# A change to a kernel

A Trainium2 kernel in Tile for eight cores. Each change is traced through the code before it is run; then its result is given, and at the end why.

## The inputs

From the reference program:

~~~python
kernel_name = 'mk_macaron_d1_jaxref_r8_966a44'
_drawn_inputs = setup_float32
def setup_float32(seed: int=0):
    np.random.seed(seed)
    _w = jnp.asarray
    def _L0_attn_setup():
        import jax, jax.numpy as jnp
        import numpy as np
        HIDDEN = 256
        KEY_DIM = 256
        NUM_HEADS = 16
        EPS = 1e-05
        def rms_norm(x, w, eps=EPS):
            ms = jnp.mean(x * x, axis=-1, keepdims=True)
            return x * jax.lax.rsqrt(ms + eps) * w
        key = jax.random.key(0)
        ks = jax.random.split(key, 6)
        bound = 1.0 / np.sqrt(HIDDEN)
        x = jax.random.normal(ks[0], (2, 256, HIDDEN), dtype=jnp.float32)
        rms_w = jnp.ones((HIDDEN,), dtype=jnp.float32)
        Wq = jax.random.uniform(ks[1], (HIDDEN, KEY_DIM), jnp.float32, -bound, bound)
        Wk = jax.random.uniform(ks[2], (HIDDEN, KEY_DIM), jnp.float32, -bound, bound)
        Wv = jax.random.uniform(ks[3], (HIDDEN, KEY_DIM), jnp.float32, -bound, bound)
        Wo = jax.random.uniform(ks[4], (KEY_DIM, HIDDEN), jnp.float32, -bound, bound)
        return {'x': x, 'rms_w': rms_w, 'Wq': Wq, 'Wk': Wk, 'Wv': Wv, 'Wo': Wo}
    _L0_attn_in = _L0_attn_setup()
    def _L0_ffn_setup():
        import jax, jax.numpy as jnp
        import numpy as np
        B, S, D, FF, E = (4, 256, 256, 1024, 2)
        key = jax.random.key(0)
        k0, k1, k2, k3, k4 = jax.random.split(key, 5)
        s = 0.02
        return {'hidden_states': jax.random.normal(k0, (B, S, D), jnp.float32), 'gate_w': jax.random.normal(k1, (E, D), jnp.float32) * s, 'w_gate': jax.random.normal(k2, (E, FF, D), jnp.float32) * s, 'w_up': jax.random.normal(k3, (E, FF, D), jnp.float32) * s, 'w_down': jax.random.normal(k4, (E, D, FF), jnp.float32) * s}
    _L0_ffn_in = _L0_ffn_setup()
    _d = {'L0_attn_x': _L0_attn_in['x'], 'L0_attn_rms_w': _L0_attn_in['rms_w'], 'L0_attn_Wq': _L0_attn_in['Wq'], 'L0_attn_Wk': _L0_attn_in['Wk'], 'L0_attn_Wv': _L0_attn_in['Wv'], 'L0_attn_Wo': _L0_attn_in['Wo'], 'L0_ffn_gate_w': _L0_ffn_in['gate_w'], 'L0_ffn_w_gate': _L0_ffn_in['w_gate'], 'L0_ffn_w_up': _L0_ffn_in['w_up'], 'L0_ffn_w_down': _L0_ffn_in['w_down']}
    _x0 = _d['L0_attn_x']
    _d['L0_attn_x'] = jax.random.normal(jax.random.fold_in(jax.random.key(0), 1), (8, 512, 256), dtype=_x0.dtype)
    del _x0
    return _d
def setup_float32(seed=0):
    import zlib
    import numpy as np
    out = dict(_drawn_inputs(seed))
    spreads = {'L0_attn_rms_w': (1.0, 0.6)}
    factors = {'L0_attn_Wq': 8.0,
     'L0_attn_Wk': 8.0,
     'L0_attn_Wv': 2.836,
     'L0_attn_Wo': 2.777,
     'L0_ffn_gate_w': 5.196,
     'L0_ffn_w_gate': 3.817,
     'L0_ffn_w_up': 3.774,
     'L0_ffn_w_down': 3.773}
    for name, (base, spread) in spreads.items():
        noise = np.random.default_rng([zlib.crc32(name.encode()), seed]).standard_normal(out[name].shape)
        drawn = base * np.exp(spread * noise) if base else spread * noise
        out[name] = jnp.asarray(drawn.astype(out[name].dtype))
    for name, factor in factors.items():
        out[name] = (out[name] * factor).astype(out[name].dtype)
    return out
def setup_inputs():
    return {k: jnp.asarray(v).astype(jnp.bfloat16) for k, v in setup_float32(0).items()}
~~~

## The kernel

This version passes the check below.

~~~python
import numpy as np
import concourse.bass as bass
import concourse.tile as tile
from concourse import mybir
from contextlib import ExitStack
BF = mybir.dt.bfloat16
F32 = mybir.dt.float32
FH = mybir.dt.float16
ALU = mybir.AluOpType
ACTF = mybir.ActivationFunctionType
ET = mybir.EngineType
SHIFT = 20.0
def input_shard_spec():
    return {"L0_attn_x": (("core_a", "core_b", "hbm"), None, None)}
def kernel(tc, ins, outs):
    nc = tc.nc
    x_d = ins["L0_attn_x"]
    out = outs[0]
    with ExitStack() as st:
        P = st.enter_context(tc.sbuf_pool(name="persist", bufs=1))
        W = st.enter_context(tc.sbuf_pool(name="work", bufs=2))
        PF = st.enter_context(tc.psum_pool(name="pf", bufs=2))
        PSC = st.enter_context(tc.psum_pool(name="psc", bufs=2))
        PM = st.enter_context(tc.psum_pool(name="pm", bufs=1))
        def ptile(shape, dt, name):
            return P.tile(shape, dt, name=name, tag=name)
        x_bf = ptile([128, 4, 256], BF, "x_bf")
        x_src = x_d[0].rearrange("(i p) d -> p i d", p=128)
        gw = ptile([128, 2, 256], BF, "gw")
        wT = {}
        for kind in ("g", "u"):
            for e in range(2):
                wT[kind, e] = ptile([128, 2, 1024], BF, f"wT{kind}{e}")
        wdT = ptile([128, 8, 2, 256], BF, "wdT")
        nc.sync.dma_start(out=x_bf[:, 0:2], in_=x_src[:, 0:2])
        nc.scalar.dma_start(out=gw[:], in_=ins["L0_ffn_gate_w"][:, :].flatten().unsqueeze(0).broadcast_to([128, 512]).rearrange("p (e d) -> p e d", e=2))
        QUEUES = (nc.sync, nc.sync)
        for ff in (slice(0, 512), slice(512, 1024)):
            for e in range(2):
                QUEUES[e].dma_start_transpose(out=wT["g", e][:, :, ff], in_=ins["L0_ffn_w_gate"][e, ff, :])
            if ff.start == 0:
                nc.sync.dma_start(out=x_bf[:, 2:4], in_=x_src[:, 2:4])
        for e in range(2):
            QUEUES[e].dma_start_transpose(out=wT["u", e][:], in_=ins["L0_ffn_w_up"][e])
        for e in range(2):
            QUEUES[e].dma_start_transpose(out=wdT[:, :, e, :], in_=ins["L0_ffn_w_down"][e])
        wraw = ptile([128, 3, 2, 256], BF, "wraw")
        wo = ptile([128, 2, 256], BF, "wo")
        for j, nm in enumerate(("L0_attn_Wq", "L0_attn_Wk", "L0_attn_Wv")):
            nc.sync.dma_start(out=wraw[:, j], in_=ins[nm][:, :].rearrange("(c p) n -> p c n", p=128))
        nc.sync.dma_start(out=wo[:], in_=ins["L0_attn_Wo"][:, :].rearrange("(c p) n -> p c n", p=128))
        rw_bf = ptile([128, 2], BF, "rw_bf")
        nc.scalar.dma_start(out=rw_bf[:], in_=ins["L0_attn_rms_w"][:].rearrange("(c p) -> p c", p=128))
        ident = ptile([128, 128], BF, "ident")
        identh = ptile([128, 128], FH, "identh")
        pm = ptile([128, 2], F32, "pm")
        gd = ptile([128, 256], F32, "gd")
        mhalf = ptile([128, 2], F32, "mhalf")
        nshift = ptile([128, 1], F32, "nshift")
        warm = ptile([128, 1], F32, "warm")
        rw = ptile([128, 2], F32, "rw")
        c1 = ptile([128, 2], F32, "c1")
        c8 = ptile([128, 2], F32, "c8")
        wqkv = ptile([128, 3, 2, 256], FH, "wqkv")
        x1 = ptile([128, 4, 256], F32, "x1")
        z = ptile([128, 4, 256], F32, "z")
        x2 = ptile([128, 4, 256], F32, "x2")
        kT = ptile([128, 2, 512], FH, "kT")
        qT = ptile([128, 2, 2, 512], FH, "qT")
        va = ptile([128, 4, 16, 17], BF, "va")
        xT2 = [ptile([128, 4, 128], FH, f"xT2{i}") for i in range(4)]
        s2 = [ptile([128, 2], F32, f"s2{i}") for i in range(4)]
        rin = ptile([128, 4, 2, 4, 2, 1], F32, "rin")
        ones = ptile([128, 1], F32, "ones")
        bad = ptile([1, 1], mybir.dt.int32, "bad")
        mine = [ptile([128, 256], BF, f"mine{i}") for i in range(3)]
        every = [ptile([128, 8, 256], BF, f"every{i}") for i in range(3)]
        mine3 = [ptile([128, 128], BF, f"mine3{j}") for j in range(2)]
        every3 = ptile([128, 8, 256], BF, "every3")
        def ln_stats(src, n):
            st6 = W.tile([128, 6], F32, name="st6", tag="st6", bufs=4)
            nc.vector.bn_stats(st6[:], src)
            mv = W.tile([128, 2], F32, name="mv", tag="mv", bufs=8)
            nc.vector.bn_aggr(mv[:], st6[:])
            ve = W.tile([128, 2], F32, name="ve", tag="ve", bufs=4)
            if n == 2:
                nc.vector.tensor_scalar(out=ve[:, 1:2], in0=mv[:, 1:2], scalar1=1.0 + 1e-5, scalar2=1e-10, op0=ALU.mult, op1=ALU.add)
            nc.vector.tensor_scalar(out=ve[:, 0:1], in0=mv[:, 1:2], scalar1=1e-5, scalar2=None, op0=ALU.add)
            rstd = W.tile([128, 2], F32, name="rstd", tag="rstd", bufs=8)
            nc.gpsimd.tensor_tensor(out=rstd[:, 0:n], in0=ve[:, 0:n], in1=mhalf[:, 0:n], op=ALU.pow)
            return mv, rstd
        def logit(src, mean, dl):
            junk = W.tile([128, 256], F32, name="junk", tag="junk")
            nc.vector.scalar_tensor_tensor(out=junk[:], in0=src, scalar=mean, in1=gd[:],
                                           op0=ALU.subtract, op1=ALU.mult, accum_out=dl)
        def masked(src, mean, r):
            xm = W.tile([128, 2, 256], FH, name="xm", tag="xm")
            for e in range(2):
                nc.vector.tensor_scalar(out=xm[:, e], in0=src, scalar1=mean, scalar2=r[:, e:e + 1],
                                        op0=ALU.subtract, op1=ALU.mult)
            return xm
        def route_pair(i, after_stats=None):
            mv = W.tile([128, 2, 2], F32, name="mvp", tag="mvp")
            st6 = [W.tile([128, 6], F32, name="st6", tag="st6", bufs=4) for _ in range(2)]
            for j in range(2):
                nc.vector.bn_stats(st6[j][:], x_bf[:, i + j])
            for j in range(2):
                nc.vector.bn_aggr(mv[:, j], st6[j][:])
            ve = W.tile([128, 2], F32, name="ve", tag="ve", bufs=4)
            nc.vector.tensor_scalar(out=ve[:], in0=mv[:, :, 1], scalar1=1e-5, scalar2=None, op0=ALU.add)
            rstd = W.tile([128, 2], F32, name="rstd", tag="rstd", bufs=8)
            nc.gpsimd.tensor_tensor(out=rstd[:], in0=ve[:], in1=mhalf[:], op=ALU.pow)
            if after_stats:
                after_stats()
            dl = W.tile([128, 2], F32, name="dlp", tag="dlp")
            for j in range(2):
                logit(x_bf[:, i + j], mv[:, j, 0:1], dl[:, j:j + 1])
            r = W.tile([128, 2, 2], F32, name="rp", tag="rp")
            nc.vector.scalar_tensor_tensor(out=r[:, :, 0], in0=dl[:], scalar=0.0, in1=rstd[:], op0=ALU.is_ge, op1=ALU.mult)
            nc.vector.scalar_tensor_tensor(out=r[:, :, 1], in0=dl[:], scalar=0.0, in1=rstd[:], op0=ALU.is_lt, op1=ALU.mult)
            xms = [masked(x_bf[:, i + j], mv[:, j, 0:1], r[:, j]) for j in range(2)]
            return xms, [(dl[:, j:j + 1], rstd[:, j:j + 1], r[:, j]) for j in range(2)]
        def route_a(src):
            mv, rs = ln_stats(src, 1)
            rstd = rs[:, 0:1]
            dl = W.tile([128, 1], F32, name="dl", tag="dl", bufs=4)
            logit(src, mv[:, 0:1], dl[:])
            r = W.tile([128, 2], F32, name="r01", tag="r01", bufs=4)
            nc.vector.tensor_scalar(out=r[:, 0:1], in0=dl[:], scalar1=0.0, scalar2=rstd, op0=ALU.is_ge, op1=ALU.mult)
            nc.vector.tensor_scalar(out=r[:, 1:2], in0=dl[:], scalar1=0.0, scalar2=rstd, op0=ALU.is_lt, op1=ALU.mult)
            return masked(src, mv[:, 0:1], r), (dl[:], rstd, r[:])
        def route_w(dl, rstd, r, s=None):
            th = W.tile([128, 1], F32, name="thr", tag="thr", bufs=4)
            nc.scalar.activation(th[:], dl, ACTF.Tanh, scale=rstd)
            q = W.tile([128, 2], F32, name="q01", tag="q01", bufs=4)
            nc.vector.scalar_tensor_tensor(out=q[:], in0=r, scalar=0.0, in1=c8[:], op0=ALU.is_gt, op1=ALU.mult)
            if s is None:
                s = W.tile([128, 2], F32, name="s01", tag="s01", bufs=4)
            nc.vector.scalar_tensor_tensor(out=s[:], in0=c1[:], scalar=th[:], in1=q[:], op0=ALU.add, op1=ALU.mult)
            return s
        def route_b(xm, on_act=True, tag="mb", xT=None):
            ps = PM.tile([128, 4, 128], FH, name="xtp", tag=tag)
            for b in range(4):
                nc.tensor.transpose(ps[:, b], xm[:].rearrange("p e d -> p (e d)")[:, b * 128:(b + 1) * 128], identh[:])
            if xT is None:
                xT = W.tile([128, 4, 128], FH, name="xT", tag="xT", bufs=4)
            (nc.scalar.copy if on_act else nc.vector.tensor_copy)(xT[:], ps[:])
            return xT
        def gu(kind, half, xT, ps, mid=None):
            for c in range(4):
                if c == 2 and mid:
                    mid()
                for b in range(4):
                    nc.tensor.matmul(ps[:, c], lhsT=wT[kind, b // 2][:, b % 2, (4 * half + c) * 128:(4 * half + c + 1) * 128], rhs=xT[:, b], start=(b == 0), stop=(b == 3))
        def bank(tag):
            return (PF if tag == "f" else PM).tile([128, 4, 128], F32, name="gu", tag=tag)[:]
        def silu(S, ps, t1):
            n = ps.shape[1]
            th = W.tile([128, n, 128], F32, name=f"th{n}", tag=f"th{n}")
            with tc.high_priority(offset=9000):
                nc.scalar.activation(th[:], ps, ACTF.Tanh, scale=0.5)
                nc.vector.scalar_tensor_tensor(out=t1, in0=th[:], scalar=1.0, in1=ps, op0=ALU.add, op1=ALU.mult)
        def f_g(S, half, tag="f", mid=None):
            if half == 0:
                S["t1"] = W.tile([128, 8, 128], F32, name="t1", tag="t1", bufs=4)
            ps = bank(tag)
            gu("g", half, S["xT"], ps, mid)
            silu(S, ps, S["t1"][:, 4 * half:4 * half + 4])
        def f_g2(S):
            S["t1"] = W.tile([128, 8, 128], F32, name="t1", tag="t1", bufs=4)
            ps = PSC.tile([128, 8, 128], F32, name="g2", tag="s")
            for half in range(2):
                gu("g", half, S["xT"], ps[:, 4 * half:4 * half + 4])
            silu(S, ps[:], S["t1"][:])
        def f_u(S, half, tag="f"):
            ps = bank(tag)
            gu("u", half, S["xT"], ps)
            if half == 0:
                S["hT"] = W.tile([128, 8, 128], BF, name="hT", tag="hT")
            with tc.high_priority(offset=9000):
              nc.vector.tensor_tensor(out=S["hT"][:, 4 * half:4 * half + 4], in0=S["t1"][:, 4 * half:4 * half + 4], in1=ps, op=ALU.mult)
        def f_d(S, half):
            if half == 0:
                S["po"] = PF.tile([128, 2, 256], F32, name="po", tag="f")
            po = S["po"]
            for c in range(4 * half, 4 * half + 4):
                nc.tensor.matmul(po[:].rearrange("p e d -> p (e d)"), lhsT=S["hT"][:, c],
                                 rhs=wdT[:, c].rearrange("p e d -> p (e d)"), start=(c == 0), stop=(c == 7))
            if half == 1:
                s = S["s"]
                t2 = W.tile([128, 256], F32, name="t2", tag="t2")
                nc.vector.scalar_tensor_tensor(out=t2[:], in0=po[:, 0], scalar=s[:, 0:1], in1=S["resid"], op0=ALU.mult, op1=ALU.add)
                nc.vector.scalar_tensor_tensor(out=S["dst"], in0=po[:, 1], scalar=s[:, 1:2], in1=t2[:], op0=ALU.mult, op1=ALU.add)
                S["done"] = True
        def f_last(S, col):
            cs = slice(col * 128, col * 128 + 128)
            po = PF.tile([128, 2, 128], F32, name="pl", tag="f")
            for c in range(8):
                nc.tensor.matmul(po[:], lhsT=S["hT"][:, c], rhs=wdT[:, c, :, cs], start=(c == 0), stop=(c == 7))
            s = S["s"]
            t2 = W.tile([128, 128], F32, name="t2l", tag="t2l")
            nc.vector.scalar_tensor_tensor(out=t2[:], in0=po[:, 0], scalar=s[:, 0:1], in1=S["resid"][:, cs], op0=ALU.mult, op1=ALU.add)
            nc.vector.scalar_tensor_tensor(out=S["dst"][col], in0=po[:, 1], scalar=s[:, 1:2], in1=t2[:], op0=ALU.mult, op1=ALU.add)
        def pieces(S):
            if S is F2[3]:
                return [(f_g, S, 0), (f_g, S, 1), (f_u, S, 0, "ma"), (f_u, S, 1, "mb"), (f_last, S, 0), (f_last, S, 1)]
            return [(f_g, S, 0), (f_g, S, 1), (f_u, S, 0), (f_u, S, 1), (f_d, S, 0), (f_d, S, 1)]
        GRP = (4, 2, 1, 1)
        groups = [(g, par) for g in range(2) for par in range(2)]
        def scores(i, u, pair, probs, mT=None):
            t = slice(i * 128, i * 128 + 128)
            n = (i + 1) * 128
            G = GRP[i]
            gs = groups[u * G:(u + 1) * G]
            sc = PSC.tile([128, 2, 512], F32, name="sc", tag="s")
            for j, (g, par) in enumerate(gs):
                for kt in range(i + 1):
                    for hh in range(2):
                        row = 64 * pair + 32 * hh
                        c0 = j * n + kt * 128
                        nc.tensor.matmul(sc[:, hh, c0:c0 + 128], lhsT=kT[row:row + 32, g, kt * 128:(kt + 1) * 128],
                                         rhs=qT[row:row + 32, par, g, t], start=True, stop=mT is None)
                        if mT is not None:
                            nc.tensor.matmul(sc[:, hh, c0:c0 + 128], lhsT=mT[1][row:row + 32, g * 8 + (2 * pair + hh) * 2 + par], rhs=mT[0][row:row + 32], start=False, stop=True)
            pt = W.tile([128, 2, G, n], BF, name=f"pT{i}", tag=f"pT{i}", bufs=(2, 4, 8, 8)[i])
            nc.scalar.activation(pt[:].rearrange("p h g n -> p h (g n)"), sc[:, :, 0:G * n], ACTF.Exp,
                                 bias=nshift[:] if mT is None else 0.0, scale=0.0625)
            nc.gpsimd.affine_select(out=pt[:, :, :, i * 128:], in_=pt[:, :, :, i * 128:], pattern=[[0, 2], [0, G], [1, 128]],
                                    compare_op=ALU.is_ge, fill=0.0, base=0, channel_multiplier=-1)
            for j, (g, par) in enumerate(gs):
                for hh in range(2):
                    probs[g, 2 * pair + hh, par] = pt[:, hh, j]
        def pv(i, g, probs, on):
            po = PM.tile([128, 4, 2, 17], F32, name="pvo", tag="mb")
            for hh in range(4):
                for par in range(2):
                    for kt in range(i + 1):
                        nc.tensor.matmul(po[:, hh, par], lhsT=probs[g, hh, par][:, kt * 128:(kt + 1) * 128], rhs=va[:, kt, g * 8 + hh * 2 + par], start=(kt == 0), stop=(kt == i))
            nc.vector.reciprocal(rin[:, i, g], po[:, :, :, 16:17])
            nc.vector.tensor_tensor(out=on[:, g], in0=po[:, :, :, 0:16], in1=rin[:, i, g].broadcast_to([128, 4, 2, 16]), op=ALU.mult)
        def new_on():
            return W.tile([128, 2, 4, 2, 16], FH, name="on", tag="on")
        def att_T(on):
            ps = PM.tile([128, 2, 128], FH, name="otp", tag="mb")
            for dc in range(2):
                nc.tensor.transpose(ps[:, dc], on[:, dc].rearrange("p a b d -> p (a b d)"), identh[:])
            oT = W.tile([128, 2, 128], FH, name="oT", tag="oT")
            nc.scalar.copy(oT[:], ps[:])
            return oT
        def att_out(i, oT):
            pw = PM.tile([128, 256], F32, name="pw", tag="mb")
            for dc in range(2):
                nc.tensor.matmul(pw[:], lhsT=oT[:, dc], rhs=wo[:, dc], start=(dc == 0), stop=(dc == 1))
            nc.vector.tensor_tensor(out=x2[:, i], in0=pw[:], in1=z[:, i], op=ALU.add)
            xm, rw_ = route_a(x2[:, i])
            route_w(*rw_, s2[i])
            return xm
        def check():
            c = W.tile([128, 64], F32, name="chk", tag="chk")
            r = rin[:].rearrange("p i g a b o -> p (i g a b o)")
            nc.vector.tensor_scalar(out=c[:], in0=r, scalar1=1e-35, scalar2=None, op0=ALU.is_ge)
            cnt = W.tile([128, 1], F32, name="cnt", tag="cnt")
            c2 = W.tile([128, 64], F32, name="chk2", tag="chk2")
            nc.vector.scalar_tensor_tensor(out=c2[:], in0=r, scalar=1e33, in1=c[:], op0=ALU.is_le, op1=ALU.mult, accum_out=cnt[:])
            ps = PM.tile([1, 1], F32, name="chkp", tag="ma")
            nc.tensor.matmul(ps[:], lhsT=cnt[:], rhs=ones[:], start=True, stop=True)
            nc.vector.tensor_scalar(out=bad[:], in0=ps[:], scalar1=8191.5, scalar2=None, op0=ALU.is_lt)
        def exact():
            cmask = W.tile([128, 128], F32, name="cmask", tag="cmask", bufs=1)
            nc.gpsimd.memset(cmask[:], 0.0)
            nc.gpsimd.affine_select(out=cmask[:], in_=cmask[:], pattern=[[-1, 128]], compare_op=ALU.is_ge, fill=-1e30, base=0, channel_multiplier=1)
            sel = W.tile([128, 16, 128], BF, name="sel", tag="sel", bufs=1)
            nc.gpsimd.memset(sel[:], -1.0)
            for q in range(4):
                nc.gpsimd.affine_select(out=sel[32 * q:32 * q + 32], in_=sel[32 * q:32 * q + 32], pattern=[[-1, 16], [0, 128]], compare_op=ALU.is_equal, fill=0.0, base=0, channel_multiplier=1)
            for i in range(4):
                t = slice(i * 128, i * 128 + 128)
                n = (i + 1) * 128
                mx = W.tile([128, 16], F32, name="mx", tag="mx")
                for g in range(2):
                    for par in range(2):
                        for hh in range(4):
                            row, h = 32 * hh, g * 8 + hh * 2 + par
                            ps = PSC.tile([128, 2, 512], F32, name="sq", tag="s")
                            nc.tensor.matmul(ps[:, 0, 0:n], lhsT=qT[row:row + 32, par, g, t], rhs=kT[row:row + 32, g, 0:n], start=True, stop=True)
                            sm = W.tile([128, 512], F32, name="sm", tag="sm")
                            nc.vector.tensor_tensor(out=sm[:, i * 128:n], in0=ps[:, 0, i * 128:n], in1=cmask[:], op=ALU.add)
                            if i:
                                nc.vector.tensor_copy(sm[:, 0:i * 128], ps[:, 0, 0:i * 128])
                            nc.vector.tensor_reduce(out=mx[:, h:h + 1], in_=sm[:, 0:n], axis=mybir.AxisListType.X, op=ALU.max)
                mb = W.tile([128, 4, 32], BF, name="mxb", tag="mxb")
                nc.gpsimd.memset(mb[:], 0.0)
                for q in range(4):
                    nc.vector.tensor_copy(mb[:, q, 0:16], mx[:])
                ps = PM.tile([128, 128], BF, name="mtp", tag="ma")
                nc.tensor.transpose(ps[:], mb[:].rearrange("p a b -> p (a b)"), ident[:])
                mT = W.tile([128, 128], BF, name="mT", tag="mT")
                nc.vector.tensor_copy(mT[:], ps[:])
                probs, on = {}, new_on()
                for u in range(4 // GRP[i]):
                    for pair in range(2):
                        scores(i, u, pair, probs, (mT, sel))
                for g in range(2):
                    pv(i, g, probs, on)
                xm = att_out(i, att_T(on))
                route_b(xm, xT=xT2[i])
                if i < 3:
                    for p in pieces(F2[i]):
                        do(p)
        def chain(i):
            t = slice(i * 128, i * 128 + 128)
            mv, rs = ln_stats(x1[:, i], 2)
            rx = W.tile([128, 256], FH, name="rx", tag="rx")
            nc.vector.tensor_scalar(out=rx[:], in0=x1[:, i], scalar1=mv[:, 0:1], scalar2=rs[:, 1:2], op0=ALU.subtract, op1=ALU.mult)
            nm = W.tile([128, 2], F32, name="nm", tag="nm", bufs=4)
            nc.vector.tensor_scalar(out=nm[:, 0:1], in0=mv[:, 0:1], scalar1=rs[:, 0:1], scalar2=-1.0, op0=ALU.mult, op1=ALU.mult)
            nc.vector.tensor_scalar(out=nm[:, 1:2], in0=rs[:, 0:1], scalar1=1.0, scalar2=None, op0=ALU.add)
            yield 0, 3.6
            ps = PM.tile([128, 2, 128], FH, name="rtp", tag="ma")
            for dc in range(2):
                nc.tensor.transpose(ps[:, dc], rx[:, dc * 128:(dc + 1) * 128], identh[:])
            rT = W.tile([128, 2, 128], FH, name="rT", tag="rT")
            nc.scalar.copy(rT[:], ps[:])
            yield 0.15, 0.8
            ps = PM.tile([128, 2, 2, 128], F32, name="qk", tag="ma")
            for j in range(2):
                for g in range(2):
                    for dc in range(2):
                        nc.tensor.matmul(ps[:, j, g], lhsT=wqkv[:, j, dc, g * 128:(g + 1) * 128], rhs=rT[:, dc], start=(dc == 0), stop=(dc == 1))
            nc.vector.tensor_copy(kT[:, :, t], ps[:, 1])
            for par in range(2):
                nc.scalar.activation(qT[:, par, :, t], ps[:, 0], ACTF.Copy, scale=pm[:, par:par + 1])
            ps = PM.tile([128, 256], F32, name="vv", tag="ma")
            for dc in range(2):
                nc.tensor.matmul(ps[:], lhsT=rT[:, dc], rhs=wqkv[:, 2, dc], start=(dc == 0), stop=(dc == 1))
            nc.scalar.copy(va[:, i, :, 0:16], ps[:].rearrange("p (h d) -> p h d", d=16))
            yield 0.8, 1.4
            while turn[0] != i:
                yield 0, 0.1
            probs, on = {}, new_on()
            G = GRP[i]
            for u in range(4 // G):
                for pair in range(2):
                    scores(i, u, pair, probs)
                    if not (i == 0 and pair == 0):
                        yield 0.2 + 0.08 * G * (i + 1), 0.25 * G * (i + 1)
            turn[0] += 1
            nc.gpsimd.tensor_scalar(out=z[:, i], in0=x1[:, i], scalar1=nm[:, 1:2], scalar2=nm[:, 0:1], op0=ALU.mult, op1=ALU.add)
            pv(i, 0, probs, on)
            yield 0.22 * (i + 1), 0.5
            pv(i, 1, probs, on)
            if i == 3:
                tail.enter_context(tc.manual_schedule(engines={ET.Pool}))
                with tc.high_priority(offset=12000):
                    check()
                    flag.append(nc.values_load(bad[0:1, 0:1], min_val=0, max_val=1))
            yield 0.22 * (i + 1), 0.8
            oT = att_T(on)
            yield 0.15, 0.7
            with tc.high_priority(offset=12000 if i == 3 else 0):
                xm = att_out(i, oT)
            if i == 0:
                open_cc()
            if i == 3:
                tail.close()
                checked[0] = True
            yield 0.27, 4.0
            S = F2[i]
            S["xT"], S["s"] = route_b(xm, xT=xT2[i]), s2[i]
            S["t"] = clk[0] + 0.27 + 0.6
            yield 0.27, 0
        turn = [0]
        checked = [False]
        flag = []
        tail = ExitStack()
        clk = [0.0]
        cc = [None]
        def open_cc():
            allb = every + [every3]
            for e in allb:
                nc.gpsimd.tensor_copy(e[:, 0, 0:1], x2[:, 0, 0:1])
            cc[0] = late.enter_context(tc.collective(replica_groups=[list(range(8))], shared_outs=[e[:] for e in allb], sems=5))
        def send(n, src, dst):
            c = cc[0]
            inc = c.remote_dma_broadcast_einops(dst[:], src[:], remote_sem=c.sems[n], repeat="R p f -> S p R f")
            c.wait_inc(c.sems[n], inc, acquire=[dst[:]])
        def finish():
            for i in range(3):
                send(i, mine[i], every[i])
                nc.sync.dma_start(out=out[:, i * 128:(i + 1) * 128, :].rearrange("r p d -> p r d"), in_=every[i][:])
            for p in pieces(F2[3])[:4]:
                do(p)
            for j in range(2):
                f_last(F2[3], j)
                send(3 + j, mine3[j], every3[:, :, j * 128:(j + 1) * 128])
            nc.sync.dma_start(out=out[:, 384:512, :].rearrange("r p d -> p r d"), in_=every3[:])
        F1 = [dict(resid=x_bf[:, i], dst=x1[:, i]) for i in range(4)]
        F2 = [dict(resid=x2[:, i], dst=mine[i][:]) for i in range(3)]
        F2.append(dict(resid=x2[:, 3], dst=[m[:] for m in mine3]))
        def do(p):
            p[0](*p[1:])
        with tc.manual_schedule(engines={ET.PE, ET.DVE, ET.Activation, ET.Pool}):
            nc.gpsimd.memset(ident[:], 1.0)
            nc.gpsimd.affine_select(out=ident[:], in_=ident[:], pattern=[[1, 128]], compare_op=ALU.is_equal, fill=0.0, base=0, channel_multiplier=-1)
            nc.vector.memset(mhalf[:], -0.5)
            nc.vector.memset(ones[:], 1.0)
            nc.vector.memset(nshift[:], -SHIFT)
            for c, v in ((c1, 1.0), (c8, 0.125)):
                nc.vector.memset(c[:, 0:1], v)
                nc.vector.memset(c[:, 1:2], -v)
            nc.scalar.activation(warm[:], nshift[:], ACTF.Tanh)
            nc.vector.tensor_copy(identh[:], ident[:])
            nc.vector.tensor_reduce(out=pm[:, 1:2], in_=ident[:].rearrange("p (a b c) -> p a b c", b=2, c=16)[:, :, 1, :], axis=mybir.AxisListType.XY, op=ALU.add)
            nc.vector.tensor_scalar(out=pm[:, 0:1], in0=pm[:, 1:2], scalar1=-1.0, scalar2=1.0, op0=ALU.mult, op1=ALU.add)
            def wp(n):
                for _ in range(n):
                    t = PF.tile([128, 8, 128], BF, name="wp", tag="f")
                    for c in range(8):
                        nc.tensor.transpose(t[:, c], ident[:], ident[:])
            def start(src):
                st6 = W.tile([128, 6], F32, name="st6", tag="st6", bufs=4)
                nc.vector.bn_stats(st6[:], src)
                mv = W.tile([128, 2], F32, name="mv", tag="mv", bufs=8)
                nc.vector.bn_aggr(mv[:], st6[:])
                ve = W.tile([128, 1], F32, name="ve1", tag="ve1")
                nc.vector.tensor_scalar(out=ve[:], in0=mv[:, 1:2], scalar1=1e-5, scalar2=None, op0=ALU.add)
                rstd = W.tile([128, 1], F32, name="rstd1", tag="rstd1")
                nc.gpsimd.tensor_tensor(out=rstd[:], in0=ve[:], in1=mhalf[:, 0:1], op=ALU.pow)
                return mv, rstd
            def weigh(src, mv, rstd):
                dl = W.tile([128, 1], F32, name="dl", tag="dl", bufs=4)
                logit(src, mv[:, 0:1], dl[:])
                r = W.tile([128, 2], F32, name="r01", tag="r01", bufs=4)
                nc.vector.tensor_scalar(out=r[:, 0:1], in0=dl[:], scalar1=0.0, scalar2=rstd[:], op0=ALU.is_ge, op1=ALU.mult)
                nc.vector.tensor_scalar(out=r[:, 1:2], in0=dl[:], scalar1=0.0, scalar2=rstd[:], op0=ALU.is_lt, op1=ALU.mult)
                return masked(src, mv[:, 0:1], r), (dl[:], rstd[:], r[:])
            wp(7)
            m0 = start(x_bf[:, 0])
            nc.vector.tensor_tensor(out=gd[:], in0=gw[:, 0], in1=gw[:, 1], op=ALU.subtract)
            nc.vector.tensor_scalar(out=gd[:], in0=gd[:], scalar1=0.5, scalar2=None, op0=ALU.mult)
            xm0, lw0 = weigh(x_bf[:, 0], *m0)
            m1 = start(x_bf[:, 1])
            F1[0]["xT"] = route_b(xm0, False, "ma")
            wp(1)
            xm1, lw1 = weigh(x_bf[:, 1], *m1)
            late_w = [lw0, lw1]
            f_g(F1[0], 0)
            def second():
                F1[1]["xT"] = route_b(xm1, True, "mb")
            f_g(F1[0], 1, mid=second)
            xms, lw = route_pair(2)
            late_w += lw
            f_g2(F1[1])
            for j in range(2):
                F1[2 + j]["xT"] = route_b(xms[j], j == 1, ("ma", "mb")[j])
            f_u(F1[0], 0)
            f_u(F1[0], 1)
            for i in range(4):
                F1[i]["s"] = route_w(*late_w[i])
            nc.gpsimd.memset(va[:, :, :, 16:17], 1.0)
            nc.gpsimd.tensor_copy(rw[:], rw_bf[:])
            f_g2(F1[2])
            for dc in range(2):
                nc.scalar.activation(wqkv[:, :, dc], wraw[:, :, dc], ACTF.Copy, scale=rw[:, dc:dc + 1])
        with ExitStack() as late:
            p1 = [pieces(S) for S in F1]
            filler = p1[0][4:] + p1[1][2:] + p1[3][:2] + p1[2][2:] + p1[3][2:]
            for S in F1:
                S["t"] = 0.0
            for S in F2[:3]:
                filler += pieces(S)
            live = []
            nxt = 0
            def run(filler, until):
                nonlocal nxt
                while (filler or live) and not until(filler):
                    ready = [c for c in live if c[1] <= clk[0]]
                    if ready:
                        c = ready[0]
                        try:
                            with tc.high_priority(offset=5000 - 1000 * c[2]):
                                cost, lat = next(c[0])
                            clk[0] += cost
                            c[1] = clk[0] + lat
                        except StopIteration:
                            live.remove(c)
                        continue
                    if filler and filler[0][1].get("t", 1e9) <= clk[0]:
                        do(filler.pop(0))
                        clk[0] += 1.08
                        if nxt < 4 and F1[nxt].get("done"):
                            live.append([chain(nxt), clk[0] + 1.0, nxt])
                            nxt += 1
                        continue
                    clk[0] += 0.05
            run(filler, lambda f: checked[0])
            with tc.If(flag[0] == 0, preferred_fallthrough_block=True, name="guard") as guard:
                run(filler, lambda f: False)
                finish()
            with guard.Else():
                exact()
                finish()
~~~

## The check

Each version is built for the chip and then run in the instruction-level simulator with its race detector on. The run must end, and the outputs must be finite and agree with the reference within bounds. A version can fail by a data race, a semaphore race, a deadlock, NaN or inf, wrong values, a read of memory that it has not written, or a refusal by the build. The simulator fills memory that was never written with NaN and refuses most reads of bytes that still belong to an earlier tile. Tile gives a tile its slot at its first write; tiles of one tag take their slots in the order in which the code first writes them, while other ready work may be reordered; a deadlock over slots is found when the kernel is built.

## Change 1, to the kernel above

~~~diff
--- before.py
+++ after.py
@@ -99,27 +99,6 @@
                 nc.vector.tensor_scalar(out=xm[:, e], in0=src, scalar1=mean, scalar2=r[:, e:e + 1],
                                         op0=ALU.subtract, op1=ALU.mult)
             return xm
-        def route_pair(i, after_stats=None):
-            mv = W.tile([128, 2, 2], F32, name="mvp", tag="mvp")
-            st6 = [W.tile([128, 6], F32, name="st6", tag="st6", bufs=4) for _ in range(2)]
-            for j in range(2):
-                nc.vector.bn_stats(st6[j][:], x_bf[:, i + j])
-            for j in range(2):
-                nc.vector.bn_aggr(mv[:, j], st6[j][:])
-            ve = W.tile([128, 2], F32, name="ve", tag="ve", bufs=4)
-            nc.vector.tensor_scalar(out=ve[:], in0=mv[:, :, 1], scalar1=1e-5, scalar2=None, op0=ALU.add)
-            rstd = W.tile([128, 2], F32, name="rstd", tag="rstd", bufs=8)
-            nc.gpsimd.tensor_tensor(out=rstd[:], in0=ve[:], in1=mhalf[:], op=ALU.pow)
-            if after_stats:
-                after_stats()
-            dl = W.tile([128, 2], F32, name="dlp", tag="dlp")
-            for j in range(2):
-                logit(x_bf[:, i + j], mv[:, j, 0:1], dl[:, j:j + 1])
-            r = W.tile([128, 2, 2], F32, name="rp", tag="rp")
-            nc.vector.scalar_tensor_tensor(out=r[:, :, 0], in0=dl[:], scalar=0.0, in1=rstd[:], op0=ALU.is_ge, op1=ALU.mult)
-            nc.vector.scalar_tensor_tensor(out=r[:, :, 1], in0=dl[:], scalar=0.0, in1=rstd[:], op0=ALU.is_lt, op1=ALU.mult)
-            xms = [masked(x_bf[:, i + j], mv[:, j, 0:1], r[:, j]) for j in range(2)]
-            return xms, [(dl[:, j:j + 1], rstd[:, j:j + 1], r[:, j]) for j in range(2)]
         def route_a(src):
             mv, rs = ln_stats(src, 1)
             rstd = rs[:, 0:1]
@@ -154,24 +133,29 @@
                     nc.tensor.matmul(ps[:, c], lhsT=wT[kind, b // 2][:, b % 2, (4 * half + c) * 128:(4 * half + c + 1) * 128], rhs=xT[:, b], start=(b == 0), stop=(b == 3))
         def bank(tag):
             return (PF if tag == "f" else PM).tile([128, 4, 128], F32, name="gu", tag=tag)[:]
-        def silu(S, ps, t1):
+        def silu(ps, t1, defer=None):
             n = ps.shape[1]
             th = W.tile([128, n, 128], F32, name=f"th{n}", tag=f"th{n}")
+            def product():
+                nc.vector.scalar_tensor_tensor(out=t1, in0=th[:], scalar=1.0, in1=ps, op0=ALU.add, op1=ALU.mult)
             with tc.high_priority(offset=9000):
                 nc.scalar.activation(th[:], ps, ACTF.Tanh, scale=0.5)
-                nc.vector.scalar_tensor_tensor(out=t1, in0=th[:], scalar=1.0, in1=ps, op0=ALU.add, op1=ALU.mult)
-        def f_g(S, half, tag="f", mid=None):
+                if defer is None:
+                    product()
+                else:
+                    defer.append(product)
+        def f_g(S, half, tag="f", mid=None, defer=None):
             if half == 0:
                 S["t1"] = W.tile([128, 8, 128], F32, name="t1", tag="t1", bufs=4)
             ps = bank(tag)
             gu("g", half, S["xT"], ps, mid)
-            silu(S, ps, S["t1"][:, 4 * half:4 * half + 4])
-        def f_g2(S):
+            silu(ps, S["t1"][:, 4 * half:4 * half + 4], defer)
+        def f_g2(S, mid, defer):
             S["t1"] = W.tile([128, 8, 128], F32, name="t1", tag="t1", bufs=4)
             ps = PSC.tile([128, 8, 128], F32, name="g2", tag="s")
             for half in range(2):
-                gu("g", half, S["xT"], ps[:, 4 * half:4 * half + 4])
-            silu(S, ps[:], S["t1"][:])
+                gu("g", half, S["xT"], ps[:, 4 * half:4 * half + 4], mid if half else None)
+            silu(ps[:], S["t1"][:], defer)
         def f_u(S, half, tag="f"):
             ps = bank(tag)
             gu("u", half, S["xT"], ps)
@@ -444,22 +428,30 @@
             wp(1)
             xm1, lw1 = weigh(x_bf[:, 1], *m1)
             late_w = [lw0, lw1]
-            f_g(F1[0], 0)
-            def second():
-                F1[1]["xT"] = route_b(xm1, True, "mb")
-            f_g(F1[0], 1, mid=second)
-            xms, lw = route_pair(2)
-            late_w += lw
-            f_g2(F1[1])
-            for j in range(2):
-                F1[2 + j]["xT"] = route_b(xms[j], j == 1, ("ma", "mb")[j])
+            t1s = []
+            def transposed(j, *a):
+                def mid():
+                    F1[j]["xT"] = route_b(*a)
+                return mid
+            f_g(F1[0], 0, defer=t1s)
+            f_g(F1[0], 1, mid=transposed(1, xm1, True, "mb"), defer=t1s)
+            m2 = start(x_bf[:, 2])
+            t1s[0]()
+            xm2, lw2 = weigh(x_bf[:, 2], *m2)
+            f_g2(F1[1], transposed(2, xm2, False, "ma"), t1s)
+            t1s[1]()
+            m3 = start(x_bf[:, 3])
+            xm3, lw3 = weigh(x_bf[:, 3], *m3)
+            late_w += [lw2, lw3]
+            f_g2(F1[2], transposed(3, xm3, True, "mb"), t1s)
+            t1s[2]()
             f_u(F1[0], 0)
             f_u(F1[0], 1)
             for i in range(4):
                 F1[i]["s"] = route_w(*late_w[i])
             nc.gpsimd.memset(va[:, :, :, 16:17], 1.0)
             nc.gpsimd.tensor_copy(rw[:], rw_bf[:])
-            f_g2(F1[2])
+            t1s[3]()
             for dc in range(2):
                 nc.scalar.activation(wqkv[:, :, dc], wraw[:, :, dc], ACTF.Copy, scale=rw[:, dc:dc + 1])
         with ExitStack() as late:
~~~

### Trace

1. The diff, hunk by hunk.
- `route_pair` goes, with tags `mvp`, `dlp`, `rp` and its use of `rstd` (`bufs=8`).
- `silu` loses `S` and gains `defer`. The DVE product into `t1` becomes the closure `product`, run at once or appended. Tags `th4`, `th8`.
- `f_g` gains `defer`. `f_g2` gains `mid` and `defer`, with `mid` handed to the second half only. PSUM tags `f` and `s`.
- The opening sequence is rewritten. Columns 2 and 3 now go through `start` and `weigh` (tags `st6`, `mv`, `ve1`, `rstd1`, `dl`, `junk`, `r01`, `xm`). Products run as `t1s[0]` to `t1s[3]`. `f_g2(F1[2])` moves ahead of `f_u`, and the transposes of columns 2 and 3 run inside `f_g2`.

2. Names and closures. Is any caller of the old signatures left? `pieces` calls `(f_g, S, 0)` and `(f_g, S, 1)`, so `defer=None` and `product()` runs inside the priority block as before. `f_g2` is called only in the opening, with three arguments both times. `product` binds `th`, `ps` and `t1` of its own `silu` call, and `transposed(j, *a)` binds its own arguments. `route_pair` has no remaining caller. Names close.

3. Does each `xT` exist before its matmuls read it? `F1[1]["xT"]` is set by the `mid` of `f_g(F1[0], 1)`, before `f_g2(F1[1])`. `F1[2]["xT"]` is set in the second half of `f_g2(F1[1])`, before `f_g2(F1[2])`. `F1[3]["xT"]` is set in `f_g2(F1[2])`, and its reader is the filler. Tag `xT` has 4 slots for four tiles. Order of creation holds.

4. Do the deferred products hold PSUM too long? The two `f` banks carry the halves of `F1[0]`. `t1s[0]` and `t1s[1]` are both on DVE ahead of `f_u(F1[0], 0)` in the code, so both banks free for it. The product `t1s[2]` also precedes `f_u`. Tag `s` has 2 slots of 4096 bytes, each two banks: `F1[1]` takes one and `F1[2]` the other. `t1s[3]` reads the second before any `scores`. `th4` holds two tiles and `th8` two, both within 2 slots. `t1` has 4 slots and three tiles so far. Nothing is stuck here.

5. The data behind `f_u(F1[0], h)`: it reads `t1` columns written by `t1s[0]` and `t1s[1]`, both earlier in the code. `t1s[2]` and `t1s[3]` write the `t1` of `F1[1]` and `F1[2]` before the filler's `f_u` on those. Written before read.

6. Tag `xm`, 2 slots. `xm2` takes the slot of `xm0`, whose last readers are the transposes of `route_b(xm0, False, "ma")`, earlier on PE. `xm3` takes the slot of `xm1`, last read in the `mid` of `f_g(F1[0], 1)`, also earlier. Those releases depend on nothing later.

7. Tags of `start`, called four times now instead of two. `st6` has `bufs=4`, `mv` has `bufs=8`. `ve1` has no `bufs`, so it takes the pool's 2 from `W = ...(name="work", bufs=2)`; each `ve1` is read only by its own Pool `pow`, so it frees soon. `rstd` comes from `W.tile([128, 1], F32, name="rstd1", tag="rstd1")`, again 2 slots. When does an `rstd1` tile die?

8. Readers of `rstd1`. `weigh` reads it as `scalar2=rstd[:]` on DVE, and also returns `(dl[:], rstd[:], r[:])`, kept as `lw0` to `lw3` in `late_w`. The loop `F1[i]["s"] = route_w(*late_w[i])` then reads it in `nc.scalar.activation(th[:], dl, ACTF.Tanh, scale=rstd)`. That loop stands after `f_g2(F1[2], ...)`, `t1s[2]()` and both `f_u` calls. So all four tiles stay live until it.

9. Slots by hand. `m0` takes `rstd1` slot 0, `m1` slot 1. `m2 = start(x_bf[:, 2])` writes a third tile with `nc.gpsimd.tensor_tensor(out=rstd[:], ...)`. A slot must be given back first. Slot 0 comes back after the activation of `route_w(*late_w[0])`, and slot 1 after that of `late_w[1]`. Before the change only `m0` and `m1` used this tag, while columns 2 and 3 used `rstd` with 8 slots, so two slots sufficed. The companion tiles `dl` and `r01` have `bufs=4` and hold four, so they do not stall; `rstd1` alone is short.

10. Can that activation run early enough? Its operands `dl` and `rstd` for column 0 exist early, so data alone would allow it. But the block opens with `tc.manual_schedule(engines={ET.PE, ET.DVE, ET.Activation, ET.Pool})`, which keeps those engines in the order of the code. Ahead of the `route_w` activations on ScalarE stand the `th8` Tanh of `f_g2(F1[1])`, the copy in `route_b` of `xm3`, and the `th8` Tanh of `f_g2(F1[2])`.

11. Follow the chain. The Tanh of `f_g2(F1[1])` reads all of `ps[:]`, written by PE matmuls, and in the second half `mid` puts the transposes of `xm2` at `c == 2`, ahead of the last matmuls on PE. Those transposes need `xm2`, which DVE makes in `masked(src, mv[:, 0:1], r)`. `r` there comes from `scalar2=rstd[:]` of `m2`. So: Pool `pow` of `m2` waits for slot 0; slot 0 waits for the ScalarE activation of `route_w(0)`; ScalarE waits for the Tanh of `f_g2(F1[1])`; that waits for PE; PE waits for `xm2`; `xm2` waits for the `pow` of `m2`. The circle closes, and no timing opens it.

12. Remaining places, briefly. `late_w` has four entries in order 0 to 3. The legality of new operands is as in `weigh` for columns 0 and 1: SBUF tiles, `[128, 1]` F32 scalars. GpSimd touches no PSUM in the changed code. The removed `after_stats` was never passed, so no wait goes with it.

13. Weighing. The only fault found is the `rstd1` tag: four tiles alive with two slots, the third write depending on itself through ScalarE, PE and DVE. It holds on every schedule that the fixed engine order permits, and it is met while slots are given out during the build, before any value could be wrong. The forecast is a deadlock over slots.

Verdict before the run: it deadlocks (chance of passing: 3 in 100).

### Result

The version deadlocked.

~~~text
concourse.bass_interp.DeadlockException: Deadlock detected!
Tile rstd1_354 (needed by I-355, InstTensorTensor from kernel.py::412) is waiting for a slot of tag 'rstd1' (without tag= or offset=, a tile's tag is its name) of pool 'work' (bufs=2); all of that tag's slots are held by rstd1_256, rstd1_275.
If the tiles on a line above must be live at the same time, raise bufs= for their tag or give some of them another tag.
Core 0, ins I-361, InstTensorScalarPtr from kernel.py::418 deadlocked waiting for instruction I-355, InstTensorTensor from kernel.py::412 to complete in instruction I-361
Core 0, ins I-362, InstTensorScalarPtr from kernel.py::419 deadlocked waiting for instruction I-355, InstTensorTensor from kernel.py::412 to complete in instruction I-362
Core 0, ins I-362, InstTensorScalarPtr from kernel.py::419 deadlocked waiting for instruction I-361, InstTensorScalarPtr from kernel.py::418 to start in instruction I-362
Core 0, ins I-364, InstTensorScalarPtr from kernel.py::99 deadlocked waiting for instruction I-361, InstTensorScalarPtr from kernel.py::418 to complete in instruction I-364
Core 0, ins I-364, InstTensorScalarPtr from kernel.py::99 deadlocked waiting for instruction I-362, InstTensorScalarPtr from kernel.py::419 to start in instruction I-364
Core 0, ins I-365, InstTensorScalarPtr from kernel.py::99 deadlocked waiting for instruction I-362, InstTensorScalarPtr from kernel.py::419 to complete in instruction I-365
Core 0, ins I-365, InstTensorScalarPtr from kernel.py::99 deadlocked waiting for instruction I-364, InstTensorScalarPtr from kernel.py::99 to start in instruction I-365
Core 0, ins I-393, InstMatmult from kernel.py::123 deadlocked waiting for instruction I-364, InstTensorScalarPtr from kernel.py::99 to complete in instruction I-393
Core 0, ins I-394, InstMatmult from kernel.py::123 deadlocked waiting for instruction I-364, InstTensorScalarPtr from kernel.py::99 to complete in instruction I-394
Core 0, ins I-394, InstMatmult from kernels/t
~~~

## Trying a fix

Steps 9 and 11 found this. Tile rstd1_354 is that of `m2`, and I-355 is its Pool `pow`; rstd1_256 and rstd1_275 are those of `m0` and `m1`, filling bufs=2. Four tiles live until `route_w`, so the tag needs four slots, like `dl` and `r01`.

~~~diff
--- before.py
+++ after.py
@@ -409,5 +409,5 @@
                 ve = W.tile([128, 1], F32, name="ve1", tag="ve1")
                 nc.vector.tensor_scalar(out=ve[:], in0=mv[:, 1:2], scalar1=1e-5, scalar2=None, op0=ALU.add)
-                rstd = W.tile([128, 1], F32, name="rstd1", tag="rstd1")
+                rstd = W.tile([128, 1], F32, name="rstd1", tag="rstd1", bufs=4)
                 nc.gpsimd.tensor_tensor(out=rstd[:], in0=ve[:], in1=mhalf[:, 0:1], op=ALU.pow)
                 return mv, rstd
~~~

With four slots for exactly four `rstd1` tiles, no `pow` waits for a release, and the circle opens. The two added slots of one F32 column are small beside the removed `mvp`, `dlp` and `rp`. A second fault could hide in the new order, but `th4`, `th8`, `xm`, `f`, `s`, `ma` and `mb` each get their slot back from work earlier in the code. A pass is likely. Chance of passing: 93 in 100.

The patched version passed the check.

The pass confirms that four slots of `rstd1` remove the deadlock and that no second fault stopped the check; the patched version was not run on a chip. The patch cures the fault. It adds no order and keeps the whole change, giving up only the SBUF space of two more slots. `ve1` can stay at two slots: each of its tiles is read only by its own `pow`.

## Why change 1 failed

The rule comes from the check's text and the message: a tile gets its slot at its first write, and when all slots of the tag are held that write waits until an earlier tile of the tag is released, which for `rstd1` is after its last reader. Before change 1 only columns 0 and 1 used `rstd1`, one tile per slot. Columns 2 and 3 shared one tile of tag `rstd` with `bufs=8`, so no write of `rstd1` waited for a `route_w` activation.

On a chip. The build stops while the instructions are being ordered, so no program exists and nothing reaches a chip.

The trace in hindsight. The forecast was right. Steps 7 to 11 decided it and hold; the message confirms the tag, the holders and the legs from Pool to PE, while the return leg through ScalarE is read from the code. The slot counts for `xm`, `t1`, `th4` and `dl` recount correctly. The patched version differs from the failing one only in the slots of `rstd1` and passed, so no fault outside that tag stood behind this one in the check.

To carry over. When a change calls a helper more often, count for each of its tags the tiles still awaiting a later reader, against `bufs=`, and check whether the reader that frees a slot stands, by its data or by a fixed engine order, behind work needing the new tile.
